# A change to a kernel

A Trainium2 kernel in raw Bass. Each change is traced through the code before it is run; then its result is given, and at the end why.

## The inputs

From the reference program:

~~~python
kernel_name = 'mk_prb_d1_jaxref_r8_40f429'
~~~

The reference program's inputs, by name, type and shape:

~~~text
L0_attn_x: float32 [4, 512, 128]
L0_attn_Wq: float32 [128, 128]
L0_attn_bq: float32 [128]
L0_attn_Wk: float32 [128, 128]
L0_attn_bk: float32 [128]
L0_attn_Wv: float32 [128, 128]
L0_attn_bv: float32 [128]
L0_attn_Wo: float32 [128, 128]
L0_attn_bo: float32 [128]
L0_ffn_w_ln1: float32 [128]
L0_ffn_w_ln2: float32 [128]
L0_ffn_W_kvd: float32 [128, 32]
L0_ffn_W_qd: float32 [128, 32]
L0_ffn_W_ku: float32 [32, 64]
L0_ffn_W_qu: float32 [32, 64]
L0_ffn_W_vu: float32 [32, 128]
L0_ffn_W_ropeq: float32 [32, 64]
L0_ffn_W_ropek: float32 [128, 64]
L0_ffn_W_o: float32 [128, 128]
L0_ffn_Wg_s: float32 [128, 128]
L0_ffn_Wu_s: float32 [128, 128]
L0_ffn_Wd_s: float32 [128, 128]
L0_ffn_Wg_r: float32 [7, 128, 128]
L0_ffn_Wu_r: float32 [7, 128, 128]
L0_ffn_Wd_r: float32 [7, 128, 128]
L0_ffn_W_router: float32 [128, 7]
L0_ffn_routing_bias: float32 [7]
~~~

## The kernel

This version passes the check below. Parts that the changes do not touch are left out, as marked.

~~~python
from contextlib import ExitStack
import numpy as np
import concourse.bass as bass
from concourse import mybir
F32 = mybir.dt.float32
BF16 = mybir.dt.bfloat16
U32 = mybir.dt.uint32
ALU = mybir.AluOpType
ACT = mybir.ActivationFunctionType
AX = mybir.AxisListType
P = 128
B = 4
S = 512
D = 128
H = 16
HD = 8
HH = HD // 2
LAT = D // 4
NT = S // P
TILES = B * NT
CHUNK = 16
DIL = 3
PAIR = 2 * CHUNK
LPH_CHUNKS = -(-S // (DIL * CHUNK))
LPH_PAIRS = -(-LPH_CHUNKS // 2)
LOCAL_PAIRS = S // PAIR
PAIRS = LOCAL_PAIRS + DIL * LPH_PAIRS
SX = LPH_CHUNKS * CHUNK * DIL
X = H // 2
VX = 2 * HD + 2
ER = 7
NE = ER + 1
LN_EPS = 1e-5
RMS_EPS = 1e-5
SCALE = float(HD) ** -0.5
NEG = -1e30
TERMS = 6
TERMS_OF = (((0, 1, 2), (3, 4), (5,)), ((1, 3, 5), (0, 4), (2,)))
SLOT = 64
QUAD_ROW = TERMS * HD
SHIFT_ROW = QUAD_ROW + NT
STACK_ROWS = SHIFT_ROW + 2
P_RING = 2
PV_WIDTH = 32
PT_RING = 1
KD_PARTS = 4
ST_PARTS = 8
KD_FIRST = 2
PICK_PARTS = 4
OUTPUT_AT = 3
WARM = {("WF",): 6, ("XT", 0, 1): 2, ("MA", 0, 0): 2, ("S", 0, 0): 10}
FILL = {}
FILL_WIDTH = 192
def columns(widths):
    at, found = 0, {}
    for name, width in widths:
        found[name] = slice(at, at + width)
        at += width
    return found, at
WIDE, WIDE_END = columns([(n, D) for n in ("Wq", "Wk", "Wv", "Wo")] + [("W_ropek", H * HH), ("W_o", D), ("W_router", ER)]
                         + [(n, 1) for n in ("bq", "bk", "bv", "w_ln1", "w_ln2")])
LATS, LAT_END = columns([("W_kvd", D), ("W_qd", D), ("W_ku", H * HH), ("W_qu", H * HH), ("W_ropeq", H * HH),
                         ("W_vu", D)])
BANKS = {"A": 2, "B": 3, "M": 2}
EARLY_IN_B = {("XT", 0, 0), ("MA", 0, 1), ("LK", 0), ("LQ", 0), ("MV", 0)}
# ... lines 66 to 85 left out
LUNITS = local_units()
NLU = len(LUNITS)
LOCAL_UNITS = LOCAL_PAIRS // 8
QUADS = -(-PAIRS // 4)
LOCAL_QUADS = LOCAL_PAIRS // 4
SEGMENTS = ((0, LOCAL_QUADS), (LOCAL_QUADS, QUADS))
def pair_tokens(pair):
    if pair < LOCAL_PAIRS:
        return PAIR * pair, 1, PAIR
    r, n = divmod(pair - LOCAL_PAIRS, LPH_PAIRS)
    return r + DIL * PAIR * n, DIL, min(PAIR, (LPH_CHUNKS - 2 * n) * CHUNK)
GROUP_ORDER = [0, 1, 2, 3]
LEAD = 2
def score_units():
    units = []
    for g in GROUP_ORDER:
        for i in reversed(range(NT)):
            n = S // ((i + 1) * P)
            units += [(i, list(range(h, min(h + n, 4 * g + 4)))) for h in range(4 * g, 4 * g + 4, n)]
    return units
UNITS = score_units()
PER_GROUP = len(UNITS) // (H // 4)
def exp_units(g, j):
    n = max(1, 512 // (S - j * P))
    return [list(range(h, h + n)) for h in range(4 * g, 4 * g + 4, n)]
SPREAD = {
# ... lines 112 to 123 left out
def merged(*parts):
    keyed = [(lo + (hi - lo) * (k + 0.5) / len(one), n, k, step)
             for n, (one, lo, hi) in enumerate(parts) for k, step in enumerate(one)]
    return [step for x in sorted(keyed, key=lambda x: x[:3]) for step in (x[3] if isinstance(x[3], list) else [x[3]])]
def plan():
    def project(b):
        return [("LN", b), ("XT", b, 0), ("LK", b), ("LQ", b)] + [("LV", b, n) for n in range(-(-QUADS // 4))] + [("XT", b, 1), ("MA", b, 0), ("MB", b),
                ("MA", b, 1)]
    def scores():
        groups = [(b, g) for b in range(B) for g in GROUP_ORDER]
        found, shift, late = [], [], []
# ... lines 135 to 156 left out
    def norm(b):
        return [("R2", b), ("R3", b), ("X2T", b), ("ROUTE", b)]
# ... lines 159 to 174 left out
    def experts(batches):
        moe = [(c, e) for c in batches for e in range(NE)]
        steps = []
        for n in range(len(moe) + 1):
            if n < len(moe):
                steps.append(("GU",) + moe[n])
            if n:
                steps.append(("DOWN",) + moe[n - 1])
        return steps
# ... lines 184 to 187 left out
    after = 1 + max(n for n, step in enumerate(rest) if step[0] == "LV")
# ... lines 189 to 209 left out
def bank_uses(step):
    kind = step[0]
    if kind in ("S", "LS", "DOWN"):
        return [("A", step)]
    if kind == "E" or step in EARLY_IN_B:
        return [("B", step)]
    if kind == "GU":
        return [("B", step + (m,)) for m in range(2)]
    if kind in ("WF", "XT", "LQ", "LK", "MA", "MB", "MV", "SHIFT", "Y", "YT", "X1", "LV", "PT", "LO", "LT", "LW",
                "X2T", "ROUTE"):
        return [("M", step)]
    return []
class Ring:
    def __init__(self, steps, name):
        uses = [use for step in steps for ring, use in bank_uses(step) if ring == name]
        self.bank = {use: n % BANKS[name] for n, use in enumerate(uses)}
        self.count = {use: n // BANKS[name] + 1 for n, use in enumerate(uses)}
def numbers(steps, kinds):
    return {s: n + 1 for n, s in enumerate([s for s in steps if s[0] in kinds])}
def as_bf16(a):
    bits = np.ascontiguousarray(a, np.float32).view(np.uint32).astype(np.uint64)
    return ((bits + 0x7FFF + ((bits >> 16) & 1)) >> 16).astype(np.uint16)
def halves(square):
    return np.tile(np.concatenate([square[0:SLOT], square[SLOT:]], axis=1), (2, 1))
def constants():
# ... lines 235 to 248 left out
    return {
        "c_eye": eye,
        "c_heads": heads,
        "c_masks": as_bf16(np.concatenate([halves(eye)] + [np.tile(m[0:SLOT, 0:SLOT], (2, 1)) for m in (causal, causal.T)],
                                          axis=1)),
        "c_rope": np.stack([np.repeat(t, H, axis=0) for t in (cosT, sinT)], axis=1),
        "c_rows": as_bf16(np.tile(np.concatenate([low, np.where(high, NEG, 0.0), np.ones((2, S))]), (1, H // 2))),
        "c_experts": np.broadcast_to(np.arange(8, dtype=np.float32), (P, 8)).copy(),
    }
def build(nc, io, out):
# ... lines 259 to 270 left out
    for step in reversed(steps):
        ahead = step if step[0] == "DOWN" else ahead
        next_down[step] = ahead
    with ExitStack() as ctx:
        def sb(name, shape, dt=F32):
            return ctx.enter_context(nc.sbuf_tensor(name, shape, dt))
        def psum(name, shape):
            return ctx.enter_context(nc.psum_tensor(name, shape, F32))
        def sem(name):
            return ctx.enter_context(nc.semaphore(name))
# ... lines 281 to 303 left out
        xn = sb("xn", [P, TILES, D])
        x1 = sb("x1", [P, NT, D])
# ... lines 306 to 310 left out
        mv = sb("mv", [P, TILES, 2])
        nrm = sb("nrm", [P, 8, TILES])
# ... lines 313 to 328 left out
        rot = sb("rot", [P, 2, S])
        parts = sb("parts", [P, 2, 3, S], BF16)
        rest = sb("rest", [P, S])
        turned_k, turned_q = [p_loc] + [rest] * (B - 1), sb("turned_q", [P, S])
# ... lines 333 to 335 left out
        shift = sb("shift", [4 * NT, 2, P], BF16)
# ... lines 337 to 353 left out
        v_dram = nc.dram_tensor("v_dram", [B, 2, 2 * P + PAIR, X // 2, QUADS, VX], F32, kind="Internal").ap()
# ... lines 355 to 366 left out
        v_out, v_diag_in = sem("v_out"), sem("v_diag_in")
        v_zeroed, v_rows_set = sem("v_zeroed"), sem("v_rows_set")
        stacks_in = [[sem(f"stacks_in{i}{hp}") for hp in range(2)] for i in range(2)]
        shift_in = [sem(f"shift_in{g}") for g in range(H // 4)]
        out_done = sem("out_done")
        set_up = sem("set_up")
        ones_set = sem("ones_set")
        v_mla_zeroed = sem("v_mla_zeroed")
        pT_cleared = sem("pT_cleared")
        xn_ready, xr_ready = sem("xn_ready"), sem("xr_ready")
        bias_added = sem("bias_added")
        summed = sem("summed")
        x2_ready = sem("x2_ready")
        sqrt_in, sqrt_out = sem("sqrt_in"), sem("sqrt_out")
        full = {name: [sem(f"full_{name}{i}") for i in range(n)] for name, n in BANKS.items()}
        drained = {name: [sem(f"drained_{name}{i}") for i in range(n)] for name, n in BANKS.items()}
        pv_done, c_drained = sem("pv_done"), sem("c_drained")
        loc_shifted = sem("loc_shifted")
        loc_exp = sem("loc_exp")
        rot_ready = sem("rot_ready")
        rounded, rest_ready = [sem(f"rounded{side}") for side in range(2)], sem("rest_ready")
        split_ready = sem("split_ready")
        gate_ready = sem("gate_ready")
        hid_ready = sem("hid_ready")
        added, finished = sem("added"), sem("finished")
# ... lines 392 to 395 left out
        def view(tile, *dims):
            return bass.AP(tile.tensor, tile.offset, [list(tile.ap[0])] + [list(d) for d in dims])
        def bank_of(use):
            ring, i, _ = where[use]
            return banks[ring][i]
        def p_of(n):
            return p_mla[(n - 1) % P_RING]
        def loc_no(step):
            return NLU * step[1] + step[2]
        def loc_step(kind, t):
            return (kind, t // NLU, t % NLU)
        def loc_rows(step):
            return min(P, PAIR * len(LUNITS[step[2]][0]))
        def loc_tiles(step):
            return -(-len(LUNITS[step[2]][0]) // 4)
        def wait_full(eng, use):
            ring, i, n = where[use]
            eng.wait_ge(full[ring][i], n)
        def wait_drained(eng, use):
            ring, i, n = where[use]
            eng.wait_ge(drained[ring][i], n)
        def wait_free(eng, use):
            ring, i, n = where[use]
            if n > 1:
                eng.wait_ge(drained[ring][i], n - 1)
        def full_by(ins, use):
            ins.then_inc(full[where[use][0]][where[use][1]], 1)
        def drained_by(ins, use):
            ins.then_inc(drained[where[use][0]][where[use][1]], 1)
        PV_PER_B = NT * (H // 4)
        K_DIAG_IN = 16 * 2 * X
        V_OUT = 16 * 4
        STACK_IN = 16 * 2 * TERMS
        SHIFT_IN = 16 * 2
        def k_halves(top, par):
            rows = slice(SLOT * top, SLOT * top + SLOT)
            to = k_part[rows, par ^ top]
            n = LPH_PAIRS - (par if LPH_CHUNKS % 2 else 0)
            return [(to[:, 0:S // 2].rearrange("p (n k) -> p n k", k=CHUNK),
                     view(kT[rows, CHUNK * par:], (PAIR, LOCAL_PAIRS), (1, CHUNK))),
                    (view(to[:, S // 2:], (CHUNK * LPH_PAIRS, DIL), (CHUNK, n), (1, CHUNK)),
                     view(kT[rows, DIL * CHUNK * par:], (1, DIL), (DIL * PAIR, n), (DIL, CHUNK)))]
        def to_stack(eng, b, side, part, hp):
            stack = (q_stack if side else k_stack)[b % 2]
            for term in TERMS_OF[side][part]:
                rows = slice(SLOT * hp + term, SLOT * hp + QUAD_ROW, TERMS)
                eng.dma_start(stack[rows, :, :], parts[hp::2, side, part, :]).then_inc(stacks_in[b % 2][hp], 16)
        block = ctx.enter_context(nc.Block())
        @block.sync
        def _(sp):
            xv = io["x"].rearrange("b (i p) d -> p b i d", p=P)
            def load_x(b):
                sp.dma_start(x[:, b * NT:(b + 1) * NT, :], xv[:, b]).then_inc(x_in[b], 16)
            def fixed_rows(n):
                for hp in range(2):
                    row = SLOT * hp + QUAD_ROW
                    sp.dma_start(q_stack[n][row:row + NT, :, :],
                                 rows_dram[0:NT].rearrange("o (a n) -> o a n", n=S)).then_inc(rows_in[n], 16)
                    sp.dma_start(k_stack[n][row:row + NT + 2, :, :],
                                 rows_dram[NT:].rearrange("o (a n) -> o a n", n=S)).then_inc(rows_in[n], 16)
# ... lines 456 to 467 left out
            for step in steps:
# ... lines 469 to 492 left out
                if step == ("ST", 0, 0):
                    for side, part in ((0, 0), (0, 1), (0, 2), (1, 1), (1, 2)):
                        if part < 2:
                            sp.wait_ge(rounded[side], part + 1)
                        else:
                            sp.wait_ge(split_ready, side + 1)
                        to_stack(sp, 0, side, part, 0)
                if kind == "ST2":
# ... lines 501 to 504 left out
                if kind == "ST" and b:
                    hp, side, n = step[2] // 4, step[2] // 2 % 2, step[2] % 2
                    if step[2] == 0 and b >= 2:
                        wait_full(sp, ("E", b - 2, GROUP_ORDER[-1], NT - 1, 0))
                    if n == 0:
                        sp.wait_ge(split_ready, 2 * b + side + 1)
                    for part in ((0,), (1, 2))[n]:
                        to_stack(sp, b, side, part, hp)
# ... lines 513 to 524 left out
                if kind == "SHIFT":
# ... lines 526 to 528 left out
                    for r in range(2):
                        sp.dma_start(q_stack[b % 2][row + r:row + r + 1, a0:a0 + 4, :].rearrange("o a (i n) -> o (a i) n", n=P),
                                     shift[:, r, :]).then_inc(shift_in[g], 16)
                if kind == "WX":
                    wait_full(sp, ("LS", B - 1, NLU - 1))
# ... lines 534 to 548 left out
        def _(pool):
            own = [0]
            def link(ins):
                own[0] += 1
                ins.then_inc(g_step, 1)
                pool.wait_ge(g_step, own[0])
            def root(n, batches, rows=2):
                c = slice(batches[0] * NT, (batches[-1] + 1) * NT)
                pool.wait_ge(sqrt_in, n)
                nc.gpsimd.tensor_tensor(nrm[:, 6:6 + rows, c], nrm[:, 4:4 + rows, c], half[:, 0:rows, c],
                                        ALU.pow).then_inc(sqrt_out, 1)
                pool.wait_ge(sqrt_out, n)
            def add_bias(b):
                tb = slice(b * NT, (b + 1) * NT)
                pool.wait_ge(late_in, 16 * 2)
                link(nc.gpsimd.tensor_tensor(x[:, tb, :], x[:, tb, :],
                                             bo_all.unsqueeze(1).broadcast_to((P, NT, D)), ALU.add))
                pool.sem_inc(bias_added, 1)
            link(nc.gpsimd.memset(half[:], 0.5))
            link(nc.gpsimd.memset(k_part[:], 0.0))
            link(nc.gpsimd.memset(q_part[:], 0.0))
            nc.gpsimd.memset(v_rows[:], 1.0).then_inc(v_rows_set, 1)
            pool.wait_ge(v_rows_set, 1)
            root(1, range(1))
            nc.gpsimd.memset(s_loc[:], 0.0).then_inc(ones_set, 1)
            nc.gpsimd.memset(v_mla[:], 0.0).then_inc(v_mla_zeroed, 1)
            pool.wait_ge(v_mla_zeroed, 1)
            nc.gpsimd.memset(v_mla[:, :, :, 0:H, 2 * HD + 1:], 1.0).then_inc(ones_set, 1)
            for step in steps:
                if step == ("ROOT",):
                    root(root_no["STATS", 1], [1])
                if step[0] == "STATS" and step[1] > 1:
                    root(root_no[step], [step[1]])
                if step[0] == "LN":
                    b = step[1]
                    tb = slice(b * NT, (b + 1) * NT)
                    pool.wait_ge(xn_ready, b + 1)
                    if b:
                        wait_full(pool, ("XT", b - 1, 1))
                        link(nc.gpsimd.tensor_tensor(xr[:], xn[:, tb, :],
                                                     nrm[:, 3, tb].unsqueeze(2).broadcast_to((P, NT, D)), ALU.mult))
                        pool.sem_inc(xr_ready, 1)
                        if b == 1:
                            add_bias(0)
                        add_bias(b)
                if step[0] == "LK":
                    b = step[1]
                    wait_drained(pool, step)
                    if b > 1:
# ... lines 598 to 603 left out
                    for top in range(1 if b == 0 else 2):
                        for par in range(2):
                            for dst, src in k_halves(top, par):
                                link(nc.gpsimd.tensor_copy(dst, src))
                    if b == 0:
                        pool.wait_ge(k_part_by_act, 1)
                    pool.sem_inc(k_part_ready, 1)
                if step[0] == "KD":
                    _, b, n = step
                    if n == 0:
                        wait_drained(pool, ("LQ", b))
                        if b:
                            wait_full(pool, ("LS", b - 1, NLU - 1))
                    top, par = divmod(n, 2)
                    rows = slice(SLOT * top, SLOT * top + SLOT)
                    to, col = q_part[rows, par ^ top], CHUNK * par
                    m = LPH_PAIRS - (par if LPH_CHUNKS % 2 else 0)
                    link(nc.gpsimd.tensor_copy(view(to[:, 0:1, col:], (PAIR, LOCAL_PAIRS), (1, CHUNK)),
                                               view(qT[rows, CHUNK * par:], (PAIR, LOCAL_PAIRS), (1, CHUNK))))
                    nc.gpsimd.tensor_copy(
                        view(to[:, LOCAL_PAIRS:, col:], (PAIR * LPH_PAIRS, DIL), (PAIR, m), (1, CHUNK)),
                        view(qT[rows, DIL * CHUNK * par:], (1, DIL), (DIL * PAIR, m), (DIL, CHUNK))).then_inc(q_part_ready, 1)
                    pool.wait_ge(q_part_ready, KD_PARTS * b + n + 1)
                if step[0] == "R2":
                    b = step[1]
                    tb = slice(b * NT, (b + 1) * NT)
                    root(root_no[step], [b], 1)
                    wait_drained(pool, ("X1", b))
                    wait_drained(pool, ("LW", b))
                    link(nc.gpsimd.tensor_tensor(x[:, tb, :], x[:, tb, :], x1[:], ALU.add))
                    pool.sem_inc(summed, 1)
                if step == ("MB", 0):
                    pool.wait_ge(rounded[0], 1)
                    nc.gpsimd.tensor_tensor(rest[:], rot[:, 0, :], parts[:, 0, 0, :], ALU.subtract).then_inc(rest_ready, 1)
                    pool.wait_ge(rounded[0], 2)
                    pool.wait_ge(rest_ready, 1)
                    nc.gpsimd.tensor_tensor(parts[:, 0, 2, :], rest[:], parts[:, 0, 1, :],
                                            ALU.subtract).then_inc(split_ready, 1)
                    pool.wait_ge(split_ready, 1)
                if step[0] == "DOWN" and step != final:
                    _, c, e = step
                    tb = slice(c * NT, (c + 1) * NT)
                    if e == 0:
                        pool.wait_ge(summed, c + 1)
                    wait_drained(pool, step)
                    link(nc.gpsimd.tensor_tensor(x[:, tb, :], x[:, tb, :], weighted[down_no[step] % 2], ALU.add))
                    pool.sem_inc(added, 1)
                if step[0] == "MB" and step[1] > 0 or step[0] == "MA" and step[1] > 0 and step[2] == 1:
                    b, side = step[1], int(step[0] == "MA")
                    n = 2 * b + side + 1
                    pool.wait_ge(rot_ready, n)
                    pool.wait_ge(split_ready, n - 1)
                    if side == 0:
                        for hp in range(2):
                            pool.wait_ge(stacks_in[(b - 1) % 2][hp], STACK_IN * ((b - 1) // 2 + 1))
                    whole = rot[:, side, :]
                    hi, mid, lo = (parts[:, side, t, :] for t in range(3))
                    link(nc.gpsimd.tensor_copy(hi, whole))
                    link(nc.gpsimd.tensor_tensor(rest[:], whole, hi, ALU.subtract))
                    link(nc.gpsimd.tensor_copy(mid, rest[:]))
                    nc.gpsimd.tensor_tensor(lo, rest[:], mid, ALU.subtract).then_inc(split_ready, 1)
                    pool.wait_ge(split_ready, n)
        @block.scalar
        def _(act):
            nc.scalar.memzero(v_diag[:].rearrange("p x s j i c -> p (x s j i c)")).then_inc(v_zeroed, 1)
# ... lines 669 to 672 left out
            nc.scalar.activation(qT[:, S:], attnT[:, S:], ACT.Identity, bias=cols[:, 0:1]).then_inc(tails_ready, 1)
            def drain(use, dst, src, bias=None, scale=None):
                wait_full(act, use)
                if bias is None and scale is None:
                    ins = nc.scalar.copy(dst, src)
                elif bias is None:
                    ins = nc.scalar.activation(dst, src, ACT.Copy, scale=scale)
                else:
                    ins = nc.scalar.activation(dst, src, ACT.Identity, bias=bias)
                drained_by(ins, use)
            for step in steps:
                kind, b = step[0], step[1] if len(step) > 1 else 0
                bank = bank_of(step) if step in where else None
                if kind == "XT":
                    dst = xrT[:, b, :] if step[2] else xnT[:, b % 2, 0:S]
                    drain(step, dst, bank[:], scale=cols[:, 3:4] if step[2] else None)
                elif kind == "LQ":
                    if b:
# ... lines 691 to 695 left out
                elif kind == "LK":
# ... lines 697 to 699 left out
                    if b == 0:
# ... lines 701 to 706 left out
                        act.wait_ge(rest_ready, 1)
                        nc.scalar.copy(parts[:, 0, 1, :], rest[:]).then_inc(rounded[0], 1)
                elif kind == "LV":
                    n = step[2]
# ... lines 711 to 734 left out
                elif step == ("MA", 0, 1):
                    act.wait_ge(rot_ready, 1)
                    nc.scalar.copy(parts[:, 0, 0, :], rot[:, 0, :]).then_inc(rounded[0], 1)
                elif kind == "YT":
                    if b:
                        act.wait_ge(summed, b)
                        act.wait_ge(x2_ready, b)
                    drain(step, yT_mla, bank[:])
                elif kind == "LR":
# ... lines 744 to 747 left out
                    else:
                        act.wait_ge(split_ready, 2)
                    nc.scalar.activation(p_loc[0:np_, 0:w], s_loc[0:np_, 0:w], ACT.Exp, scale=SCALE).then_inc(loc_exp, 1)
                elif kind == "PT":
                    t, np_, tiles = loc_no(step), loc_rows(step) // PAIR, loc_tiles(step)
# ... lines 753 to 756 left out
                    for top in range(2):
                        rows = slice(SLOT * top, SLOT * top + SLOT)
                        to = pT_loc[rows, t % PT_RING]
                        nc.scalar.copy(view(to[:, top, 0, 0:], (P, 2 * tiles), (PAIR, np_), (1, CHUNK)),
                                       view(bank[rows, 0:], (P, 2 * tiles), (PAIR, np_), (1, CHUNK)))
                        for g in range(2):
                            ins = nc.scalar.copy(
                                view(to[:, 1 - top, g, CHUNK:], (2 * P, tiles), (PAIR, np_), (1, CHUNK)),
                                view(bank[rows, P * (1 - g) + CHUNK:], (2 * P, tiles), (PAIR, np_), (1, CHUNK)))
                    drained_by(ins, step)
                elif kind == "LT" and step[2] < LOCAL_UNITS:
                    if b and step[2] == 0:
                        wait_full(act, ("LW", b - 1))
                    drain(step, attnT[:, 2 * P * step[2]:2 * P * step[2] + 2 * P], bank[:, 0:2 * P], bias=cols[:, 2:3])
                elif kind == "X2T":
                    drain(step, x2T[:, b, :], bank[:], scale=cols[:, 4:5])
                elif kind == "E":
                    _, b, g, j, u = step
                    n, w = pv_no[("PV", b, g, j)], S - j * P
                    heads = exp_units(g, j)[u]
                    if n > P_RING and u == 0:
                        act.wait_ge(pv_done, n - P_RING)
                    wait_full(act, step)
                    src = bank[:, 0:w * len(heads)].rearrange("p (h q) -> p h q", q=w)
                    m = heads[0] - 4 * g
                    drained_by(nc.scalar.activation(p_of(n)[:, m:m + len(heads), 0:w], src,
                                                    ACT.Exp, scale=SCALE), step)
                elif kind == "PV" and step[3] == NT - 1 and step[2] % 2:
                    _, b, g, _ = step
                    act.wait_ge(pv_done, pv_no[step])
                    if g == 3:
                        wait_full(act, ("Y", b, 1))
                    elif b:
                        wait_full(act, ("Y", b - 1, 3))
                    nc.scalar.copy(oT_mla[:], bank_c[:]).then_inc(c_drained, 1)
                elif kind == "ROUTE":
                    act.wait_ge(logits_ready, b + 1)
                    nc.scalar.activation(rt[:, 1, :, 0:ER], rt[:, 0, :, 0:ER], ACT.Exp, scale=-1.0).then_inc(logits_exp, 1)
                elif kind == "GU":
                    n = gu_no[step]
                    wait_full(act, step + (0,))
                    if n > 2:
                        act.wait_ge(hid_ready, n - 2)
                    nc.scalar.activation(gate[n % 2], bank_of(step + (0,))[:], ACT.Tanh, scale=0.5).then_inc(gate_ready, 1)
                elif kind == "DOWN" and step != final:
                    _, c, e = step
                    n = down_no[step]
                    wait_full(act, step)
# ... lines 805 to 811 left out
                    if e == 0:
                        ins = nc.scalar.activation(weighted[n % 2], down, ACT.Copy, scale=0.5)
                    else:
                        for i in range(NT):
                            ins = nc.scalar.activation(weighted[n % 2][:, i, :], down[:, i, :], ACT.Copy,
                                                       scale=expert_w[:, c * NT + i, e - 1:e])
                    drained_by(ins, step)
        @block.vector
        def _(dve):
            own = [0]
            def link(ins):
                own[0] += 1
                ins.then_inc(v_step, 1)
                dve.wait_ge(v_step, own[0])
            def begin_statistics(batches):
# ... lines 827 to 837 left out
                link(nc.vector.reciprocal(nrm[:, 2, c], nrm[:, 4, c]))
                nc.vector.tensor_tensor(nrm[:, 5, c], mv[:, c, 1], nrm[:, 2, c], ALU.mult).then_inc(sqrt_in, 1)
            def end_statistics(batches, n):
                c = slice(batches[0] * NT, (batches[-1] + 1) * NT)
                dve.wait_ge(sqrt_out, n)
                link(nc.vector.reciprocal(nrm[:, 2, c], nrm[:, 6, c]))
                link(nc.vector.tensor_scalar(nrm[:, 1, c], nrm[:, 7, c], RMS_EPS, None, ALU.add))
                link(nc.vector.reciprocal(nrm[:, 3, c], nrm[:, 1, c]))
# ... lines 846 to 853 left out
            for step in steps:
# ... lines 855 to 859 left out
                elif kind == "WF":
# ... lines 861 to 865 left out
                    def to(n, d0, d1, e):
                        return w_mla[:, n, d0:d1, :, e].rearrange("p d (b m) -> p d b m", m=4)
                    part = HH // 2
                    for e in range(2):
                        for side, plain, turn in ((0, ku, rk), (1, qu, rq)):
                            nc.vector.tensor_copy(to(side, 0, HH, e), plain[:, e])
                            nc.vector.tensor_copy(to(side, HH, HD, e), turn[:, e])
                            nc.vector.tensor_copy(to(2, HH * side, HH * side + part, e), turn[:, e, part:])
                            nc.vector.tensor_copy(to(2, HH * side + part, HH * side + HH, e), turn[:, e, 0:part])
                    drained_by(nc.vector.tensor_copy(w_mla_v[:], bank[:, 192:192 + D]), step)
                    for t in range(NT):
                        last = nc.vector.tensor_scalar(xn[:, t, :], x[:, t, :], mv[:, t, 0:1], nrm[:, 2, t:t + 1],
                                                       ALU.subtract, ALU.mult)
                    last.then_inc(xn_ready, 1)
                elif kind == "LN":
                    if b == 0:
                        link(nc.vector.tensor_tensor(nrm[:, 0, tb], nrm[:, 2, tb], nrm[:, 3, tb], ALU.mult))
                        for t in range(NT):
                            last = nc.vector.tensor_scalar(xr[:, t, :], x[:, t, :], mv[:, t, 0:1], nrm[:, 0, t:t + 1],
                                                           ALU.subtract, ALU.mult)
                        last.then_inc(xr_ready, 1)
                        continue
                    end_statistics([b], root_no["STATS", b])
                    for t in range(b * NT, b * NT + NT):
                        last = nc.vector.tensor_scalar(xn[:, t, :], x[:, t, :], mv[:, t, 0:1], nrm[:, 2, t:t + 1],
                                                       ALU.subtract, ALU.mult)
                    last.then_inc(xn_ready, 1)
                elif kind == "MA":
                    side = step[2]
                    if b:
                        dve.wait_ge(split_ready, 2 * (b - 1) + side + 1)
                    dve.wait_ge(rope_in, 16)
                    wait_full(dve, step)
                    drained_by(nc.vector.tensor_tensor(rot[:, side, :], bank[:], rope[:, 0, :], ALU.mult), step)
                    if side:
                        wait_drained(dve, ("MB", b))
                        wait_drained(dve, step)
                        nc.vector.tensor_tensor(rot[SLOT:, 1, :], rot[SLOT:, 1, :], turned_q[SLOT:, :],
                                                ALU.add).then_inc(rot_ready, 1)
                    if step == ("MA", 0, 1):
                        left = turned_k[0]
                        dve.wait_ge(rot_ready, 2)
                        nc.vector.tensor_copy(parts[:, 1, 0, :], rot[:, 1, :]).then_inc(rounded[1], 1)
                        dve.wait_ge(rounded[1], 1)
                        link(nc.vector.tensor_tensor(left[:], rot[:, 1, :], parts[:, 1, 0, :], ALU.subtract))
                        nc.vector.tensor_copy(parts[:, 1, 1, :], left[:]).then_inc(rounded[1], 1)
                        dve.wait_ge(rounded[1], 2)
                        dve.wait_ge(split_ready, 1)
                        nc.vector.tensor_tensor(parts[:, 1, 2, :], left[:], parts[:, 1, 1, :],
                                                ALU.subtract).then_inc(split_ready, 1)
                elif step == final:
                    wait_full(dve, step)
                    dve.wait_ge(added, down_no[step] - 1)
                    for i in range(NT):
                        last = nc.vector.scalar_tensor_tensor(x[:, b * NT + i, :], bank[:, i * D:(i + 1) * D],
                                                              expert_w[:, b * NT + i, NE - 2:NE - 1], x[:, b * NT + i, :],
                                                              ALU.mult, ALU.add)
                        if i % 2:
                            last.then_inc(finished, 1)
                elif kind == "MB":
                    if b:
                        dve.wait_ge(rot_ready, 2 * b)
                        dve.wait_ge(split_ready, 2 * b)
                    wait_full(dve, step)
                    link(nc.vector.tensor_tensor(turned_k[b][SLOT:, :], bank[0:SLOT, :], rope[0:SLOT, 1, :], ALU.mult))
                    nc.vector.tensor_tensor(rot[SLOT:, 0, :], rot[SLOT:, 0, :], turned_k[b][SLOT:, :],
                                            ALU.add).then_inc(rot_ready, 1)
                    drained_by(nc.vector.tensor_tensor(turned_q[SLOT:, :], bank[SLOT:, :], rope[SLOT:, 1, :], ALU.mult), step)
                elif kind == "KD" and b == 0:
                    n = step[2]
                    if n == 0:
                        dve.wait_ge(heads_in, 16)
                        dve.wait_ge(k_part_ready, 1)
                    if n < KD_FIRST:
                        for a in range(2):
                            ins = nc.vector.tensor_scalar(k_diag[:, a, n, :], k_part[:, a, :], head_mask[:, a, n:n + 1],
                                                          None, ALU.mult)
                        ins.then_inc(k_diag_by_dve, 1)
                elif kind == "S":
                    i, heads = UNITS[step[2]]
                    w = (i + 1) * P
                    wait_full(dve, step)
                    src = bank[:, 0:w * len(heads)].rearrange("p (h k) -> p h k", k=w)
                    g, m = heads[0] // 4, heads[0] % 4
                    drained_by(nc.vector.tensor_reduce(neg_max[:, g, m:m + len(heads), i], src, AX.X, ALU.max, negate=True), step)
                elif kind == "SHIFT":
                    n = b * (H // 4) + GROUP_ORDER.index(step[2])
                    wait_full(dve, step)
                    if n:
                        before = GROUP_ORDER[n % (H // 4) - 1]
                        dve.wait_ge(shift_in[before], SHIFT_IN * (b + 1 if n % (H // 4) else b))
                    link(nc.vector.tensor_copy(shift[:, 0, :], bank[0:4 * NT, 0:P]))
                    drained_by(nc.vector.tensor_tensor(shift[:, 1, :], bank[0:4 * NT, 0:P], shift[:, 0, :],
                                                       ALU.subtract), step)
                elif kind == "LS":
                    t, np_, n = loc_no(step), loc_rows(step), H * loc_tiles(step)
                    sc = bank[0:np_, 0:n * CHUNK].rearrange("p (h k) -> p h k", k=CHUNK)
                    wait_full(dve, step)
                    link(nc.vector.tensor_reduce(row_max[0:np_, 0:n], sc, AX.X, ALU.max))
                    if t:
                        dve.wait_ge(loc_exp, t)
                    else:
                        dve.wait_ge(ones_set, 1)
                    drained_by(nc.vector.tensor_tensor(s_loc[0:np_, 0:n * CHUNK].rearrange("p (h k) -> p h k", k=CHUNK), sc,
                                                       row_max[0:np_, 0:n].unsqueeze(2).broadcast_to((np_, n, CHUNK)),
                                                       ALU.subtract), step)
                    wait_drained(dve, step)
                    dve.sem_inc(loc_shifted, 1)
                elif kind == "LO":
                    t, np_, n = loc_no(step), loc_rows(step), loc_tiles(step)
# ... lines 976 to 978 left out
                    den = view(bank[0:np_, 0:], (2 * X * (HD + 1), n), (X * (HD + 1) + HD, 2), (HD + 1, X))
                    link(nc.vector.reciprocal(rden[0:np_, 0:H * n].rearrange("p (t g x) -> p t g x", g=2, x=X), den))
                    for i in range(n):
                        o = view(bank[0:np_, 2 * X * (HD + 1) * i + 1:], (X * (HD + 1) - 1, 2), (HD + 1, X), (1, HD))
                        ins = nc.vector.tensor_tensor(
                            y_loc[0:np_, i, :].rearrange("p (g x d) -> p g x d", g=2, x=X), o,
                            rden[0:np_, H * i:H * i + H].rearrange("p (g x) -> p g x", g=2).unsqueeze(3)
                            .broadcast_to((np_, 2, X, HD)), ALU.mult)
                    drained_by(ins, step)
                elif kind == "LT" and step[2] >= LOCAL_UNITS:
                    wait_full(dve, step)
                    if step[2] == LOCAL_UNITS:
                        for l in range(LOCAL_UNITS):
                            wait_drained(dve, ("LT", b, l))
                    for run in LUNITS[step[2]][1]:
                        w, c = CHUNK * run["n"], CHUNK * run["at"]
                        to = attnT[:, run["token"]:run["token"] + run["step"] * (w - 1) + 1:run["step"]]
                        ins = nc.vector.scalar_tensor_tensor(out=to, in0=bank[:, c:c + w], scalar=cols[:, 2:3], in1=to,
                                                             op0=ALU.add, op1=ALU.add)
                    drained_by(ins, step)
                elif kind == "LW":
                    dve.wait_ge(bias_added, b + 1)
                    wait_full(dve, step)
                    drained_by(nc.vector.tensor_tensor(x[:, tb, :], bank[:].rearrange("p (i d) -> p i d", i=NT),
                                                       x[:, tb, :], ALU.add), step)
                elif kind == "Y":
                    g = step[2]
# ... lines 1006 to 1011 left out
                        wait_full(dve, ("YT", b - 1))
                        wait_drained(dve, ("Y", b - 1, 3))
                    den = rden_mla[:].rearrange("p (n a) -> p n a", a=2)
                    link(nc.vector.reciprocal(den, o[:, :, :, HD]))
                    c = HD * (g - 1)
                    drained_by(nc.vector.tensor_tensor(
                        y_places[:, :, c:c + 2 * HD].rearrange("p n (a d) -> p n a d", a=2), o[:, :, :, 0:HD],
                        den.unsqueeze(3).broadcast_to((P, H, 2, HD)), ALU.mult), step)
                elif kind == "X1":
                    wait_full(dve, step)
                    if b:
                        dve.wait_ge(summed, b)
                    drained_by(nc.vector.tensor_tensor(x1[:], bank[:].rearrange("p (i d) -> p i d", i=NT),
                                                       xn[:, tb, :], ALU.add), step)
                elif kind == "R2":
                    wait_drained(dve, ("X1", b))
                    for t in range(b * NT, b * NT + NT):
                        last = nc.vector.tensor_tensor_reduce(xn[:, t, :], x1[:, t - b * NT, :], x1[:, t - b * NT, :], 1.0 / D, 0.0,
                                                              ALU.mult, ALU.add, nrm[:, 4, t:t + 1])
                    last.then_inc(sqrt_in, 1)
                elif kind == "R3":
                    dve.wait_ge(sqrt_out, root_no["R2", b])
                    link(nc.vector.tensor_scalar(nrm[:, 1, tb], nrm[:, 6, tb], RMS_EPS, None, ALU.add))
                    link(nc.vector.reciprocal(nrm[:, 2, tb], nrm[:, 1, tb]))
                    for t in range(b * NT, b * NT + NT):
                        last = nc.vector.tensor_scalar(xn[:, t, :], x1[:, t - b * NT, :], nrm[:, 2, t:t + 1], None, ALU.mult)
                    last.then_inc(x2_ready, 1)
                elif kind == "ROUTE":
                    wait_full(dve, step)
                    drained_by(nc.vector.tensor_tensor(rt[:, 0, :, 0:ER],
                                                       bank[:, 0:NT * ER].rearrange("p (t e) -> p t e", e=ER),
                                                       router_bias.unsqueeze(1).broadcast_to((P, NT, ER)), ALU.add), step)
                    wait_drained(dve, step)
                    nc.vector.memset(rt[:, 3, :, ER:], -1.0).then_inc(logits_ready, 1)
                elif kind == "PICK" and step[2] == 0:
                    dve.wait_ge(logits_exp, b + 1)
                    link(nc.vector.tensor_scalar(rt[:, 1, :, 0:ER], rt[:, 1, :, 0:ER], 1.0, None, ALU.add))
                    link(nc.vector.reciprocal(rt[:, 3, :, 0:ER], rt[:, 1, :, 0:ER]))
                    for t in range(NT):
                        last = nc.vector.max(rt[:, 2, t, :], rt[:, 3, t, :])
                    link(last)
                elif kind == "PICK" and step[2] == 1:
                    for t in range(NT):
                        last = nc.vector.max_index(rt_idx[:, t, :], rt[:, 2, t, :], rt[:, 3, t, :])
                    link(last)
                elif kind == "PICK" and step[2] == 2:
                    link(nc.vector.tensor_copy(rt[:, 0, :, :], rt_idx[:]))
                    link(nc.vector.tensor_tensor(rt_sum[:, 0, :], rt[:, 2, :, 0], rt[:, 2, :, 1], ALU.add))
                    link(nc.vector.reciprocal(rt_sum[:, 1, :], rt_sum[:, 0, :]))
                    link(nc.vector.tensor_scalar(rt_sum[:, 1, :], rt_sum[:, 1, :], 0.5, None, ALU.mult))
                elif kind == "PICK":
                    link(nc.vector.tensor_tensor(rt[:, 2, :, 0:2], rt[:, 2, :, 0:2],
                                                 rt_sum[:, 1, :].unsqueeze(2).broadcast_to((P, NT, 2)), ALU.mult))
                    chosen, share = (rt[:, n, :, 0:2].rearrange("p t n -> p n t").unsqueeze(3).broadcast_to((P, 2, NT, 8))
                                     for n in (0, 2))
                    link(nc.vector.tensor_tensor(rt[:, 4:6, :, :], chosen,
                                                 expert_ids[:].unsqueeze(1).unsqueeze(1).broadcast_to((P, 2, NT, 8)), ALU.is_equal))
                    link(nc.vector.tensor_tensor(rt[:, 4:6, :, :], rt[:, 4:6, :, :], share, ALU.mult))
                    nc.vector.tensor_tensor(expert_w[:, tb, :], rt[:, 4, :, :], rt[:, 5, :, :], ALU.add).then_inc(picked, 1)
                    dve.wait_ge(picked, b + 1)
                elif kind == "GU":
# ... lines 1073 to 1086 left out
        def _(pe):
            pe.wait_ge(set_up, 1)
            pe.wait_ge(eye_in, 16)
            def half_of(h):
                return slice(SLOT * (h // 8), SLOT * (h // 8) + SLOT)
            def fill(step, to):
                for _ in range(FILL.get(step, 0)):
                    for n in range(2):
                        rows = slice(SLOT * n, SLOT * n + SLOT)
                        nc.tensor.matmul(to[:, FILL_WIDTH * n:FILL_WIDTH * n + FILL_WIDTH], masks[rows, 0:P],
                                         masks[rows, 0:FILL_WIDTH], start=True, stop=True, skip_group_check=True)
            def maxima_matmul(step, n):
                b, (i, heads) = step[1], UNITS[step[2]]
                h, w = heads[n], (i + 1) * P
                rows = slice(half_of(h).start, half_of(h).start + SHIFT_ROW)
                return nc.tensor.matmul(bank_of(step)[:, n * w:(n + 1) * w],
                                        q_stack[b % 2][rows, h % 8, i * P:(i + 1) * P],
                                        k_stack[b % 2][rows, h % 8, 0:w], start=n == 0, stop=False,
                                        skip_group_check=True)
            def mask(to, heads, low, triangle):
                half = half_of(heads[0])
                return nc.tensor.matmul(to, half_eye[half, low, :],
                                        triangle[half, :].unsqueeze(1).broadcast_to((SLOT, len(heads), SLOT)),
                                        start=False, stop=True, skip_group_check=True)
            def maxima_mask(step, low):
                i, heads = UNITS[step[2]]
                n, w = len(heads), (i + 1) * P
                c = w - P + SLOT * low
                return mask(bank_of(step)[:, 0:n * w].rearrange("p (n w) -> p n w", n=n)[:, :, c:c + SLOT], heads, low, causal)
            def exp_matmul(step, m):
                _, b, g, j, u = step
                h, w = exp_units(g, j)[u][m], S - j * P
                rows = slice(half_of(h).start, half_of(h).start + STACK_ROWS)
                nc.tensor.matmul(bank_of(step)[:, m * w:(m + 1) * w], k_stack[b % 2][rows, h % 8, j * P:(j + 1) * P],
                                 q_stack[b % 2][rows, h % 8, j * P:], start=m == 0, stop=False, skip_group_check=True)
            def exp_mask(step, low):
                _, b, g, j, u = step
                heads, w = exp_units(g, j)[u], S - j * P
                n, c = len(heads), SLOT * low
                return mask(bank_of(step)[:, 0:n * w].rearrange("p (n w) -> p n w", n=n)[:, :, c:c + SLOT], heads, low, causalT)
            for step in steps:
# ... lines 1128 to 1140 left out
                elif kind in ("XT", "X2T"):
                    second = kind == "X2T"
                    if second:
                        pe.wait_ge(x2_ready, b + 1)
                    else:
                        pe.wait_ge(xr_ready if step[2] else xn_ready, b + 1)
                    for i in range(NT):
                        src = xr[:, i, :] if not second and step[2] else xn[:, b * NT + i, :]
# ... lines 1149 to 1158 left out
                    full_by(nc.tensor.matmul(bank[:], w_mla[:, 2 if kind == "MB" else step[2]].rearrange("p d a e -> p (d a e)"), xrT[:, b, :], start=True,
                                             stop=True), step)
# ... lines 1161 to 1182 left out
                elif kind == "SHIFT":
                    g = step[2]
                    wait_drained(pe, ("S", b, PER_GROUP * (GROUP_ORDER.index(g) + 1) - 1))
                    wait_free(pe, step)
                    full_by(nc.tensor.transpose(bank_of(step)[0:4 * NT, 0:P],
                                                neg_max[:, g].rearrange("p a i -> p (a i)"), eye[:]), step)
                elif kind == "E":
                    _, b, g, j, u = step
                    if (j, u) == (0, 0):
                        pe.wait_ge(shift_in[g], SHIFT_IN * (b + 1))
                    other = beside.get(step)
                    if other:
# ... lines 1195 to 1235 left out
                elif kind == "YT":
                    wait_drained(pe, ("Y", b, GROUP_ORDER[-1]))
                    for i in range(NT):
                        last = nc.tensor.transpose(bank[:, i * P:(i + 1) * P], y_mla[:, i, :], eye[:])
# ... lines 1240 to 1331 left out
_TURNED = ("Wq", "Wk", "Wv", "Wo", "W_kvd", "W_qd")
_NAMES = ["L0_attn_" + n for n in ("x", "Wq", "bq", "Wk", "bk", "Wv", "bv", "Wo", "bo")] + ["L0_ffn_" + n for n in (
    "w_ln1", "w_ln2", "W_kvd", "W_qd", "W_ku", "W_qu", "W_vu", "W_ropeq", "W_ropek", "W_o", "Wg_s", "Wu_s", "Wd_s",
    "Wg_r", "Wu_r", "Wd_r", "W_router", "routing_bias")]
def kernel(**inputs):
# ... lines 1337 to 1351 left out
    for name, a in laid.items():
        arrays[f"in_{name}"] = a
        io[name] = nc.dram_tensor(f"in_{name}", a.shape, _mybir.dt.from_np(a.dtype), kind="ExternalInput").ap()
    out = nc.dram_tensor("out_0", (B, S, D), _mybir.dt.float32, kind="ExternalOutput").ap()
# ... lines 1356 to 1359 left out
~~~

## The check

Each version is built for the chip and then run in the instruction-level simulator with its race detector on. The run must end, and the outputs must be finite and agree with the reference within bounds. A version can fail by a data race, a semaphore race, a deadlock, NaN or inf, wrong values, a read of memory that it has not written, or a refusal by the build. The simulator fills memory that was never written with NaN and refuses most reads of bytes that still belong to an earlier tile.

## Change 1, to the kernel above

~~~diff
--- before.py
+++ after.py
@@ -376,7 +376,9 @@
         xn_ready, xr_ready = sem("xn_ready"), sem("xr_ready")
         bias_added = sem("bias_added")
         summed = sem("summed")
-        x2_ready = sem("x2_ready")
+        norms_ready = sem("norms_ready")
+        shift_rounded = sem("shift_rounded")
+        scales_ready, x2_ready = sem("scales_ready"), sem("x2_ready")
         sqrt_in, sqrt_out = sem("sqrt_in"), sem("sqrt_out")
         full = {name: [sem(f"full_{name}{i}") for i in range(n)] for name, n in BANKS.items()}
         drained = {name: [sem(f"drained_{name}{i}") for i in range(n)] for name, n in BANKS.items()}
@@ -624,6 +626,13 @@
                         view(to[:, LOCAL_PAIRS:, col:], (PAIR * LPH_PAIRS, DIL), (PAIR, m), (1, CHUNK)),
                         view(qT[rows, DIL * CHUNK * par:], (1, DIL), (DIL * PAIR, m), (DIL, CHUNK))).then_inc(q_part_ready, 1)
                     pool.wait_ge(q_part_ready, KD_PARTS * b + n + 1)
+                if step[0] == "LN" and step[1]:
+                    b = step[1]
+                    pool.wait_ge(norms_ready, b)
+                    for t in range(b * NT, b * NT + NT):
+                        last = nc.gpsimd.tensor_scalar(xn[:, t, :], x[:, t, :], mv[:, t, 0:1], nrm[:, 2, t:t + 1],
+                                                       ALU.subtract, ALU.mult)
+                    last.then_inc(xn_ready, 1)
                 if step[0] == "R2":
                     b = step[1]
                     tb = slice(b * NT, (b + 1) * NT)
@@ -651,8 +660,11 @@
                 if step[0] == "MB" and step[1] > 0 or step[0] == "MA" and step[1] > 0 and step[2] == 1:
                     b, side = step[1], int(step[0] == "MA")
                     n = 2 * b + side + 1
-                    pool.wait_ge(rot_ready, n)
+                    wait_drained(pool, ("MA", b, side))
+                    wait_drained(pool, ("MB", b))
                     pool.wait_ge(split_ready, n - 1)
+                    turned = turned_q if side else turned_k[b]
+                    link(nc.gpsimd.tensor_tensor(rot[SLOT:, side, :], rot[SLOT:, side, :], turned[SLOT:, :], ALU.add))
                     if side == 0:
                         for hp in range(2):
                             pool.wait_ge(stacks_in[(b - 1) % 2][hp], STACK_IN * ((b - 1) // 2 + 1))
@@ -789,6 +801,19 @@
                     elif b:
                         wait_full(act, ("Y", b - 1, 3))
                     nc.scalar.copy(oT_mla[:], bank_c[:]).then_inc(c_drained, 1)
+                elif kind == "SHIFT":
+                    n = b * (H // 4) + GROUP_ORDER.index(step[2])
+                    wait_full(act, step)
+                    if n:
+                        before = GROUP_ORDER[n % (H // 4) - 1]
+                        act.wait_ge(shift_in[before], SHIFT_IN * (b + 1 if n % (H // 4) else b))
+                    nc.scalar.copy(shift[:, 0, :], bank[0:4 * NT, 0:P]).then_inc(shift_rounded, 1)
+                elif kind == "R3":
+                    act.wait_ge(scales_ready, b + 1)
+                    for i in range(NT):
+                        t = b * NT + i
+                        last = nc.scalar.activation(xn[:, t, :], x1[:, i, :], ACT.Copy, scale=nrm[:, 2, t:t + 1])
+                    last.then_inc(x2_ready, 1)
                 elif kind == "ROUTE":
                     act.wait_ge(logits_ready, b + 1)
                     nc.scalar.activation(rt[:, 1, :, 0:ER], rt[:, 0, :, 0:ER], ACT.Exp, scale=-1.0).then_inc(logits_exp, 1)
@@ -886,10 +911,7 @@
                         last.then_inc(xr_ready, 1)
                         continue
                     end_statistics([b], root_no["STATS", b])
-                    for t in range(b * NT, b * NT + NT):
-                        last = nc.vector.tensor_scalar(xn[:, t, :], x[:, t, :], mv[:, t, 0:1], nrm[:, 2, t:t + 1],
-                                                       ALU.subtract, ALU.mult)
-                    last.then_inc(xn_ready, 1)
+                    dve.sem_inc(norms_ready, 1)
                 elif kind == "MA":
                     side = step[2]
                     if b:
@@ -897,7 +919,7 @@
                     dve.wait_ge(rope_in, 16)
                     wait_full(dve, step)
                     drained_by(nc.vector.tensor_tensor(rot[:, side, :], bank[:], rope[:, 0, :], ALU.mult), step)
-                    if side:
+                    if side and b == 0:
                         wait_drained(dve, ("MB", b))
                         wait_drained(dve, step)
                         nc.vector.tensor_tensor(rot[SLOT:, 1, :], rot[SLOT:, 1, :], turned_q[SLOT:, :],
@@ -923,13 +945,15 @@
                         if i % 2:
                             last.then_inc(finished, 1)
                 elif kind == "MB":
+                    if b == 1:
+                        dve.wait_ge(rot_ready, 2)
                     if b:
-                        dve.wait_ge(rot_ready, 2 * b)
                         dve.wait_ge(split_ready, 2 * b)
                     wait_full(dve, step)
                     link(nc.vector.tensor_tensor(turned_k[b][SLOT:, :], bank[0:SLOT, :], rope[0:SLOT, 1, :], ALU.mult))
-                    nc.vector.tensor_tensor(rot[SLOT:, 0, :], rot[SLOT:, 0, :], turned_k[b][SLOT:, :],
-                                            ALU.add).then_inc(rot_ready, 1)
+                    if b == 0:
+                        nc.vector.tensor_tensor(rot[SLOT:, 0, :], rot[SLOT:, 0, :], turned_k[b][SLOT:, :],
+                                                ALU.add).then_inc(rot_ready, 1)
                     drained_by(nc.vector.tensor_tensor(turned_q[SLOT:, :], bank[SLOT:, :], rope[SLOT:, 1, :], ALU.mult), step)
                 elif kind == "KD" and b == 0:
                     n = step[2]
@@ -954,7 +978,7 @@
                     if n:
                         before = GROUP_ORDER[n % (H // 4) - 1]
                         dve.wait_ge(shift_in[before], SHIFT_IN * (b + 1 if n % (H // 4) else b))
-                    link(nc.vector.tensor_copy(shift[:, 0, :], bank[0:4 * NT, 0:P]))
+                    dve.wait_ge(shift_rounded, n + 1)
                     drained_by(nc.vector.tensor_tensor(shift[:, 1, :], bank[0:4 * NT, 0:P], shift[:, 0, :],
                                                        ALU.subtract), step)
                 elif kind == "LS":
@@ -1021,6 +1045,7 @@
                     wait_full(dve, step)
                     if b:
                         dve.wait_ge(summed, b)
+                        dve.wait_ge(x2_ready, b)
                     drained_by(nc.vector.tensor_tensor(x1[:], bank[:].rearrange("p (i d) -> p i d", i=NT),
                                                        xn[:, tb, :], ALU.add), step)
                 elif kind == "R2":
@@ -1032,10 +1057,7 @@
                 elif kind == "R3":
                     dve.wait_ge(sqrt_out, root_no["R2", b])
                     link(nc.vector.tensor_scalar(nrm[:, 1, tb], nrm[:, 6, tb], RMS_EPS, None, ALU.add))
-                    link(nc.vector.reciprocal(nrm[:, 2, tb], nrm[:, 1, tb]))
-                    for t in range(b * NT, b * NT + NT):
-                        last = nc.vector.tensor_scalar(xn[:, t, :], x1[:, t - b * NT, :], nrm[:, 2, t:t + 1], None, ALU.mult)
-                    last.then_inc(x2_ready, 1)
+                    nc.vector.reciprocal(nrm[:, 2, tb], nrm[:, 1, tb]).then_inc(scales_ready, 1)
                 elif kind == "ROUTE":
                     wait_full(dve, step)
                     drained_by(nc.vector.tensor_tensor(rt[:, 0, :, 0:ER],
~~~

### Trace

1. The hunks, in order.
 - Semaphores: `norms_ready`, `shift_rounded` and `scales_ready` are added; `x2_ready` keeps its name.
 - Pool, after the KD block: a new `LN` block for b > 0 waits `norms_ready`, writes `xn` from `x`, `mv` and `nrm[:, 2]`, and increments `xn_ready`.
 - Pool, MB/MA for b > 0: the `rot_ready` wait becomes drained waits on MA and MB, and Pool does the `rot` add.
 - Scalar: new `SHIFT` branch (bank to `shift[:, 0]`) and new `R3` branch (`x1` to `xn`).
 - Vector LN for b > 0: the `xn` loop becomes `dve.sem_inc(norms_ready, 1)`.
 - Vector MA and MB: `rot` adds only for b == 0; the `rot_ready` wait only for b == 1.
 - Vector SHIFT: the copy becomes a wait on `shift_rounded`.
 - Vector X1: an added wait on `x2_ready`.
 - Vector R3: keeps the two small operations, and increments `scales_ready`.

2. Semaphore declarations. Three more names. The Trainium skill's overview gives the 256 semaphores on the core, of which some are reserved; lines 355 to 366 and 392 to 395 are left out, so the total cannot be formed. No other buffer grows.

3. Pool `LN`, who increments `xn_ready`? At b = 0, `WF` on Vector does `last.then_inc(xn_ready, 1)`, giving 1. For b > 0 the Vector increment was removed, so the only printed source is now Pool's new block: `last.then_inc(xn_ready, 1)`. The readers are PE at XT with step[2] = 0, waiting for b + 1, and Pool itself: `pool.wait_ge(xn_ready, b + 1)` in the older `if step[0] == "LN":` block. Does Pool meet its own wait before or after its own increment?

4. The Pool loop body by hand for step ("LN", 0): the older block waits for `xn_ready` >= 1, which WF meets; `if b:` is false. The new block is skipped, since step[1] is 0. Pool goes on.

5. For step ("LN", 1): the conditions are tested in text order within the same iteration. The older `LN` block comes before `LK`, `KD` and the new block, and its first instruction is `pool.wait_ge(xn_ready, 2)`. The count is 1 from WF. The second increment is on the new block's last `tensor_scalar`, later in Pool's own stream. Waits are executed by the engine's own sequencer in stream order, so the increment is never issued. Could another engine supply it? Vector LN b = 1 now does only `end_statistics` and `dve.sem_inc(norms_ready, 1)`. Lines 846 to 853 are not shown, but the diff does not alter them, and an extra increment there would have made the old counts of b + 1 overrun. PE's XT(1, 0) waits for the same value 2, so PE stops as well. The stop holds on every schedule: Pool waits for itself.

6. A second matter in the same block: which `x` does the new block read? In the older block, at b = 1, `add_bias(0)` and `add_bias(b)` run first, and `link(... x[:, tb, :] + bo_all ...)` writes x in place. The new block afterwards computes `x - mv[0]` times `nrm[:, 2]`, with `mv` taken from x before the bias unless begin_statistics (partly left out) says otherwise. The older order had `xn_ready` reached before the bias was added. So `xn` would be off by `bo` times the scale, a wrong value if `bo` is not zero. Also `xr` is formed there from `xn[:, tb, :]`, which nobody would yet have written for batch 1. Both lie behind the wait that never ends.

7. Vector LN: does `dve.sem_inc(norms_ready, 1)` come after `nrm[:, 2]` has landed? The PSUM page warns that a sequencer increment only follows dispatch. In `end_statistics`, `link(nc.vector.reciprocal(nrm[:, 2, c], ...))` waits on `v_step`, so completion is known. That closes.

8. Pool MB/MA, b = 1, side 0: the waits are drained MA(1, 0), drained MB(1), `split_ready` >= 2. `turned_k[1]` is `rest`; Vector's MB links the product into it, and the drained increment rides on the later turned_q product. Pool's link on the add precedes `subtract` into `rest`. Side 1: drained MA(1, 1), MB(1), `split_ready` >= 3; `turned_q` is complete. Does Vector overwrite early at b = 2? MB(2) waits `split_ready` >= 4, and MA(2, 0) waits 3. At b = 3 these become 6 and 5. Each covers the preceding Pool read. This closes.

9. The `rot_ready` count: increments are now only two, from MB 0 and MA(0, 1). Remaining printed waits ask for 1 or 2, with `if b == 1` for MB. No printed waiter needs more.

10. SHIFT: Scalar waits full, then `shift_in`, copies and increments `shift_rounded`; Vector waits n + 1 (n = 0 gives 1, n = 15 gives 16) and then reads the bank. Two readers of one bank are a collision hazard in the PSUM page, yet here they are ordered, and drained follows Vector's read. The Scalar copy writes bf16 to SBUF, legal. `bank` is defined, as SHIFT is in the "M" uses.

11. R3: Scalar waits `scales_ready` b + 1, whose increment is on the reciprocal. `x1` was read by R2 and written by X1; the new X1 wait `x2_ready` >= b protects `x1` from overwrite. The scale is a [P, 1] fp32 operand, legal in SBUF. `nrm[:, 2]` for later batches uses other columns. Vector's R2 writes to `xn` finish before its `sqrt_in`, which Pool waits on before `sqrt_out`; that orders Scalar's write.

12. Gpsimd `tensor_scalar` takes two pointer scalars of one dtype, all in SBUF; no PSUM operand. No refusal is visible.

13. Weighing. Nothing printed ahead of ("LN", 1) fails, and the SHIFT and R3 handovers close. The fault met first, certain on every schedule, is Pool waiting for `xn_ready` >= 2 ahead of its own second increment. The unwritten `xn` and then the biased `x` would come next but are never reached. The forecast is a hang.

Verdict before the run: it deadlocks (chance of passing: 2 in 100).

### Result

The version deadlocked.

~~~text
DeadlockException: Deadlock detected!
simulate(): machine quiescent with 33 timeline(s) still parked — deadlock:
  core 0 I-116: parked on SemWait { wait: SyncWait { sync_type: semaphore, id: 160, ant_name: Some("drained_M1"), wait_mode: sem_ge_imm, wait_value: Some(7), wait_reg: None }, receive_overhead_ns: 0 }
  core 0 I-2206: parked on SemWait { wait: SyncWait { sync_type: semaphore, id: 147, ant_name: Some("full_A0"), wait_mode: sem_ge_imm, wait_value: Some(5), wait_reg: None }, receive_overhead_ns: 7 }
  core 0 I-3622: parked on SemWait { wait: SyncWait { sync_type: semaphore, id: 137, ant_name: Some("xn_ready"), wait_mode: sem_ge_imm, wait_value: Some(2), wait_reg: None }, receive_overhead_ns: 29 }
[cut]
~~~

## Trying a fix

Step 5 found this: I-3622 is parked on `xn_ready` for 2, the count that PE's XT(1, 0) waits for and that Pool's wait at LN 1 asks for too, ahead of its only further increment. The message is cut and names no engine. The repair must write `xn` before that wait, hence also before `xr` and `add_bias` (step 6).

~~~diff
--- before.py
+++ after.py
@@ -585,4 +585,10 @@
                     b = step[1]
                     tb = slice(b * NT, (b + 1) * NT)
+                    if b:
+                        pool.wait_ge(norms_ready, b)
+                        for t in range(b * NT, b * NT + NT):
+                            last = nc.gpsimd.tensor_scalar(xn[:, t, :], x[:, t, :], mv[:, t, 0:1], nrm[:, 2, t:t + 1],
+                                                           ALU.subtract, ALU.mult)
+                        last.then_inc(xn_ready, 1)
                     pool.wait_ge(xn_ready, b + 1)
                     if b:
@@ -627,11 +633,4 @@
                         view(qT[rows, DIL * CHUNK * par:], (1, DIL), (DIL * PAIR, m), (DIL, CHUNK))).then_inc(q_part_ready, 1)
                     pool.wait_ge(q_part_ready, KD_PARTS * b + n + 1)
-                if step[0] == "LN" and step[1]:
-                    b = step[1]
-                    pool.wait_ge(norms_ready, b)
-                    for t in range(b * NT, b * NT + NT):
-                        last = nc.gpsimd.tensor_scalar(xn[:, t, :], x[:, t, :], mv[:, t, 0:1], nrm[:, 2, t:t + 1],
-                                                       ALU.subtract, ALU.mult)
-                    last.then_inc(xn_ready, 1)
                 if step[0] == "R2":
                     b = step[1]
~~~

Pool now raises `xn_ready` to b + 1 before it waits for that count, and the wait covers the `xn` writes and `x` reads before `xr` and the bias. No space or total count changes. The risk is a fault hidden by the stop: Scalar's `YT` waits for `x2_ready` at b, which Scalar's own `R3` must raise earlier in a partly left-out step order. The other handovers appear closed, so passing is likely. Chance of passing: 83 in 100.

The patched version passed the check.

The pass confirms that raising `xn_ready` ahead of Pool's wait ends the deadlock, and that `YT` gets its `x2_ready` counts in the simulator; the patched version was not run on a chip. It cures the fault, adds no order beyond the data's own and gives up no part of the change. "its only further increment" is too narrow: the same line would also run at LN 2 and LN 3. No single hunk was tested alone.

## Why change 1 failed

The deciding rule comes from the code: an increment behind its own engine's wait cannot satisfy it. Before the change Vector made this increment, so Pool's wait had another engine behind it. A chip would hang too (not run), since the sequencer takes its stream in order.

The trace in hindsight. Step 5 decided it. Step 11 holds: the `sqrt_in` increment sits on the last of Vector's four R2 writes to `xn`, so its order rests on Vector completing in stream order, and the patched version keeps those lines. Step 6's second fault, `xn` computed from biased `x` and `xr` from unwritten `xn`, was real in the order of the code but never reached; the patched version lacks it, as the loop now precedes both. The pass bears out steps 8 to 12 for the simulator only.

To carry over. When a producer moves onto an engine that already waits for that producer's semaphore, check that the increments which that wait counts come ahead of it in the engine's stream, and that the moved work reads its inputs before the in-place updates that it must not see.
